# A change to a kernel

A Trainium2 kernel in raw Bass. Each change is traced through the code before it is run; then its result is given, and at the end why.

## The inputs

The reference program's inputs, by name, type and shape:

~~~text
x: float32 [6250, 256]
src: int32 [100000]
dst: int32 [100000]
L0_gnn_W_self: float32 [256, 256]
L0_gnn_W_neigh: float32 [256, 256]
L0_gnn_b: float32 [256]
L0_ffn_gamma: float32 [256]
L0_ffn_beta: float32 [256]
L0_ffn_Wr: float32 [256, 8]
L0_ffn_br: float32 [8]
L0_ffn_W1: float32 [8, 256, 512]
L0_ffn_b1: float32 [8, 512]
L0_ffn_W2: float32 [8, 512, 256]
L0_ffn_b2: float32 [8, 256]
~~~

## The kernel

This version passes the check below. Parts that the changes do not touch are left out, as marked.

~~~python
from contextlib import ExitStack
import concourse.bass as bass
from concourse import mybir
P = 128
F32 = mybir.dt.float32
I32 = mybir.dt.int32
ALU = mybir.AluOpType
ACT = mybir.ActivationFunctionType
AX = mybir.AxisListType
EPS = 1e-5
GT = 4
# ... lines 12 to 17 stand in the diff
    NB = NP // P
    NT = src.shape[1]
    NG = NT // GT
    NI = NG // GS
    DK = D // P
    NE, _, H = w1.shape
    HK = H // P
    R = D + 2
    NJ = (2 * NP + NE * (P - 1)) // P
# ... lines 27 to 33 stand in the diff
        def sem(name):
            return ctx.enter_context(nc.semaphore(name))
        bank = [ctx.enter_context(nc.psum_tensor(f"bank{i}", [P, 512], F32)) for i in range(8)]
        res = sb("res", [P, NB, D])
        w2_sb = res[:, :, :].rearrange("p b d -> p (b d)")[:, 0:HK * NE * D].rearrange("p (k e d) -> p k e d", k=HK, e=NE)
# ... lines 39 to 43 left out
        agg = sb("agg", [P, NB + 1, R])
        ring = sb("ring", [P, GS * GT, R])
        pool_a = ring[:, :, :].rearrange("p a r -> p (a r)")
        onehot = sb("onehot", [P, GS, GT, P])
        onehot_flat = onehot[:, :, :, :].rearrange("p a b c -> p (a b c)")
# ... lines 49 to 53 left out
        gb_sb = sb("gb_sb", [P, 2, DK])
        ident = sb("ident", [P, P])
        upper = sb("upper", [P, P])
        ones = sb("ones", [P, P])
        zrow = sb("zrow", [P, 1, R])
# ... lines 59 to 69 stand in the diff
        in_first = sb("in_first", [P, NG])
        base_f = in_first[0:1, :]
        in_second = sb("in_second", [P, NG])
        n_missed = sb("n_missed", [P, 2])
        missed_i = sb("missed_i", [1, 1], I32)
        stats = sb("stats", [P, NB, 6])
        mv = sb("mv", [P, NB, 2])
        rstd = sb("rstd", [P, NB])
        nmr = sb("nmr", [P, NB])
        stage = [sb("stage", [P, D]), onehot_flat[:, 2 * D:3 * D]]
        stage_t = [onehot_flat[:, s * D:(s + 1) * D].rearrange("p (k t) -> p k t", k=DK) for s in range(2)]
        stage_f = sb("stage_f", [P, DK, P])
# ... lines 82 to 91 left out
        stats_flat = stats[:, :, :].rearrange("p b s -> p (b s)")
        v1 = stats_flat[:, 2 * NB:3 * NB]
        v2 = sb("v2", [P, NB])
        i1 = stats_flat[:, 3 * NB:4 * NB]
        p1 = sb("p1", [P, NB])
# ... lines 97 to 118 stand in the diff
        x_in = [sem(f"x_in{c}") for c in range(LC_N)]
        w2_in = sem("w2_in")
        w1_in = sem("w1_in")
        b2_in = sem("b2_in")
        consts = sem("consts")
        zeroed = sem("zeroed")
        agg_zero = sem("agg_zero")
        ring_ones = sem("ring_ones")
        var_ready = sem("var_ready")
        root_ready = sem("root_ready")
# ... lines 129 to 135 stand in the diff
        miss_bc = sem("miss_bc")
        miss_ready = sem("miss_ready")
        idx_ready = sem("idx_ready")
        gathered = [sem(f"gathered{q}") for q in range(GS)]
        hot_ready = sem("hot_ready")
        summed = [sem(f"summed{q}") for q in range(GS)]
        added = [sem(f"added{q}") for q in range(GS)]
        f_staged = sem("f_staged")
        f_turned = sem("f_turned")
        f_copied = sem("f_copied")
        f_product = sem("f_product")
# ... lines 147 to 150 left out
        m_sum = sem("m_sum")
# ... lines 152 to 154 left out
        n_turned = [sem(f"n_turned{s}") for s in range(2)]
        n_copied = [sem(f"n_copied{s}") for s in range(2)]
        n_product = [sem(f"n_product{s}") for s in range(2)]
        x1_ready = [sem(f"x1_ready{s}") for s in range(2)]
        st1_ready = sem("st1_ready")
        z_ready = sem("z_ready")
        st2_ready = sem("st2_ready")
        xn_ready = sem("xn_ready")
# ... lines 163 to 176 stand in the diff
        xt_ready = sem("xt_ready")
        h_done = sem("h_done")
        h_biased = sem("h_biased")
# ... lines 180 to 183 left out
        y_ready = sem("y_ready")
        y_free = sem("y_free")
        y_biased = sem("y_biased")
        y_added = sem("y_added")
        chain = sem("chain")
        gate = sem("gate")
        gate_pe = sem("gate_pe")
        gate_act = sem("gate_act")
        block = ctx.enter_context(nc.Block())
# ... lines 193 to 199 stand in the diff
            for c in range(LC_N):
                s = slice(c * LC, (c + 1) * LC)
                sp.dma_start(res[:, s, :], x_v[:, s, :]).then_inc(x_in[c], 16)
            sp.dma_start(src_sb[:, :], src).then_inc(src_in, 16)
            sp.dma_start(ws_sb[:, :, :], w_self.rearrange("(k p) n -> p k n", p=P)).then_inc(small_in, 16)
            sp.dma_start(wn_sb[:, :, :], w_neigh.rearrange("(k p) n -> p k n", p=P)).then_inc(small_in, 16)
            sp.dma_start(bg_sb[:, :], b_gnn).then_inc(small_in, 16)
            sp.dma_start(wr_sb[:, :, :], w_r.rearrange("(k p) n -> p k n", p=P)).then_inc(small_in, 16)
            sp.dma_start(br_sb[:, :], b_r.broadcast_to([P, NE])).then_inc(small_in, 16)
            sp.dma_start(gb_sb[:, 0, :], gamma).then_inc(small_in, 16)
            sp.dma_start(gb_sb[:, 1, :], beta).then_inc(small_in, 16)
            for c in range(LC_N):
# ... lines 212 to 222 stand in the diff
                sp.dma_start(w1_sb[:, k, :, :], w1[:, k * P:(k + 1) * P, :].rearrange("e p h -> p e h")).then_inc(w1_in, 16)
            sp.dma_start(b1_sb, b1.broadcast_to([P, NE * H]).rearrange("p (e h) -> p e h", e=NE)).then_inc(w1_in, 16)
            sp.wait_ge(deg_ready, 1)
            sp.dma_start(b2_sb, b2.broadcast_to([P, NE * D]).rearrange("p (e d) -> p e d", e=NE)).then_inc(b2_in, 16)
            sp.dma_start(out[NP:NP + P, :], zrow[:, 0, 0:D]).then_inc(x1_out, 16)
            sp.wait_ge(st1_ready, NB + 1)
            for c in range(LC_N):
                s = slice(c * LC, (c + 1) * LC)
                sp.dma_start(out_v[:, s, :], res[:, s, :]).then_inc(x1_out, 16)
            sp.wait_ge(z_ready, NB)
# ... lines 233 to 268 stand in the diff
                    pool.wait_ge(idx_ready, GS * i + q + 1)
                    pool.wait_ge(summed[q], i + 1)
                    pool.sem_inc(gate, 1)
                    for t in range(GT):
                        pool.indirect_dma_start(ring[:, q * GT + t, 0:D], None, table,
                                                bass.IndirectOffsetOnAxis(idx[:, q, t:t + 1], 0)).then_inc(gathered[q], 16)
            pool.wait_ge(miss_ready, 1)
            n_miss = pool.value_load(missed_i[0:1, 0:1], min_val=0, max_val=NT * P)
            for q in range(GS):
                pool.wait_ge(summed[q], NI + 1)
            with pool.If(n_miss > 0):
                with pool.Fori(0, NT) as t:
                    pool.wait_ge(m_sum, NB * t + 1)
                    pool.tensor_copy(idx[:, 0, 0:1], src_sb[:, bass.ds(t, 1)]).then_inc(m_idx, 1)
                    pool.wait_ge(m_idx, t + 1)
# ... lines 284 to 329 stand in the diff
                act.wait_ge(stats_ready, c + 1)
                for b in range(c * LC, (c + 1) * LC):
                    act.activation(feat[:, b, :], res[:, b, :], ACT.Identity, bias=nmr[:, b:b + 1],
                                   scale=rstd[:, b:b + 1]).then_inc(feat_ready, 1)
            act.wait_ge(feat_ready, NB)
            act.wait_ge(src_in, 16)
            with act.Fori(0, NI) as i:
                for q in range(GS):
                    act.wait_ge(summed[q], i + 1)
                    act.copy(idx[:, q, :], src_sb[:, bass.ds(i * GS * GT + q * GT, GT)]).then_inc(idx_ready, 1)
# ... lines 340 to 349 stand in the diff
                act.wait_ge(n_turned[s], n + 1)
                act.activation(stage[s][:, :], agg[:, bass.ds(b, 1), 0:D], ACT.Copy, scale=rstd[:, bass.ds(b, 1)]).then_inc(n_staged[s], 1)
            def mean_turned(n, s):
                act.wait_ge(n_turned[s], n + 2)
                act.wait_ge(n_product[s], n + 1)
                act.copy(stage_t[s], bank[s][:, 0:D].rearrange("p (k t) -> p k t", k=DK)).then_inc(n_copied[s], 1)
# ... lines 356 to 362 left out
            root(0, NB, LC_N + 1)
            act.wait_ge(st1_ready, NB + 1)
            with act.Fori(0, NB) as b:
                act.activation(agg[:, bass.ds(b, 1), 0:D], res[:, bass.ds(b, 1), :], ACT.Identity,
# ... lines 367 to 378 stand in the diff
            def hidden_turned(j):
                act.wait_ge(gt_done, j + 1)
                if not isinstance(j, int) or j > 0:
                    act.wait_ge(y_done, j)
                act.copy(ht, bank[2][:, :].rearrange("p (k t) -> p k t", k=HK)).then_inc(ht_ready, 1)
            gelu(0)
            hidden_turned(0)
            with act.Fori(1, NJ) as j:
                gelu(j)
# ... lines 388 to 394 stand in the diff
            pe.matmul(bank[6][:, 0:NG], ones[0:1, :], base_f, start=True, stop=True).then_inc(base_bc, 1)
            pe.wait_ge(miss_sum, 1)
# ... lines 397 to 404 stand in the diff
                for q in range(GS):
                    pe.wait_ge(hot_ready, GS * i + q + 1)
                    pe.wait_ge(gathered[q], 16 * GT * (i + 1))
                    pe.wait_ge(added[q], i + 1)
                    for t in range(GT):
                        last = pe.matmul(bank[q][:, 0:D + 1], onehot[:, q, t, :], ring[:, q * GT + t, 0:D + 1],
# ... lines 411 to 424 left out
            with pe.If(n_miss > 0):
                with pe.Fori(0, NT) as t:
                    pe.wait_ge(m_gathered, 16 * (t + 1))
                    pe.sem_inc(gate_pe, 1)
                    with pe.Fori(0, NB) as w:
                        pe.wait_ge(m_hot, NB * t + w + 1)
                        pe.wait_ge(m_add, NB * t + w + 1)
                        pe.matmul(bank[0][:, 0:D + 1], onehot[:, 0, 0, :], ring[:, 0, 0:D + 1],
                                  start=True, stop=True).then_inc(m_sum, 1)
# ... lines 434 to 442 stand in the diff
                                     start=(k == 0), stop=(k == DK - 1))
                last.then_inc(done[s], 1)
            for turns, products in (((n_staged, n_copied, n_turned), (n_copied, x1_ready, wn_sb, D, n_product)),
                                    ((r_staged, r_copied, r_turned), (r_copied, logit_ready, wr_sb, NE, r_product))):
# ... lines 447 to 450 left out
                    turn_block(i + 1, 0, *turns)
                    product(i, 1, *products)
                product(NB // 2, 0, *products)
# ... lines 454 to 460 stand in the diff
            def expert_of(j):
                return pe.value_load(expert_i[0:1, bass.ds(j, 1)], min_val=0, max_val=NE - 1)
            def turn_rows(j, n, s):
                pe.wait_ge(row_in[s], 16 * (n + 1))
# ... lines 465 to 472 stand in the diff
                for k in range(DK):
                    last = pe.matmul(bank[1][:, :], xt[s][:, k, :], w1_sb[:, k, bass.ds(e, 1), :], start=(k == 0), stop=(k == DK - 1))
                last.then_inc(h_done, 1)
            def turn_hidden(j):
                pe.wait_ge(gelu_done, j + 1)
                if not isinstance(j, int) or j > 0:
                    pe.wait_ge(ht_ready, j)
# ... lines 480 to 502 stand in the diff
                for s in range(XS):
# ... lines 504 to 514 stand in the diff
                dve.sem_inc(s, 1)
            links = [0]
            def link(ins):
                links[0] += 1
                ins.then_inc(chain, 1)
                dve.wait_ge(chain, links[0])
# ... lines 521 to 528 left out
            for c in range(LC_N):
                dve.wait_ge(x_in[c], 16)
                for b in range(c * LC, (c + 1) * LC):
                    last = dve.bn_stats(stats[:, b, :], res[:, b, :])
                link(last)
                for b in range(c * LC, (c + 1) * LC):
                    last = dve.bn_aggr(mv[:, b, :], stats[:, b, :])
                link(last)
                scale_and_shift(c * LC, (c + 1) * LC, c + 1).then_inc(stats_ready, 1)
            dve.wait_ge(base_bc, 1)
            dve.wait_ge(consts, 7)
            link(dve.tensor_copy(base_i[:, :], bank[6][:, 0:NG]))
            by_group = inside[:, :].rearrange("p (g t) -> p g t", t=GT)
# ... lines 542 to 559 stand in the diff
            link(dve.tensor_scalar(in_first[:, :], in_second[:, :], -1.0, 1.0, ALU.mult, ALU.add))
            dve.wait_ge(miss_bc, 1)
            dve.tensor_copy(missed_i[:, :], bank[7][0:1, 0:1]).then_inc(miss_ready, 1)
            dve.wait_ge(agg_zero, 1)
# ... lines 564 to 570 stand in the diff
                blk = dve.value_load(block_i[0:1, bass.ds(g, 1)], min_val=0, max_val=NB - 1)
                dve.wait_ge(summed[q], i + 2)
                if q:
                    dve.wait_ge(added[q - 1], i + 2)
                else:
                    dve.wait_ge(added[GS - 1], i + 1)
                for n, mask in ((0, in_first), (1, in_second)):
                    a = agg[:, bass.ds(blk + n, 1), 0:D + 1].rearrange("p o d -> p (o d)")
# ... lines 579 to 589 stand in the diff
                dve.tensor_tensor(r, r, bank[5][:, 0:D], ALU.add).then_inc(res_added, 1)
            n_miss = dve.value_load(missed_i[0:1, 0:1], min_val=0, max_val=NT * P)
            dve.wait_ge(added[GS - 1], NI + 1)
            with dve.If(n_miss > 0):
                with dve.Fori(0, NT) as t:
                    with dve.Fori(0, NB) as w:
                        dve.wait_ge(m_sum, NB * t + w + 1)
# ... lines 597 to 619 left out
            for b in range(NB):
                last = dve.bn_aggr(mv[:, b, :], stats[:, b, :])
            link(last)
            scale_and_shift(0, NB, LC_N + 1).then_inc(st1_ready, 1)
            with dve.Fori(0, NB) as b:
                dve.wait_ge(z_ready, b + 1)
                dve.bn_stats(stats[:, bass.ds(b, 1), :].rearrange("p o d -> p (o d)"),
                             agg[:, bass.ds(b, 1), 0:D].rearrange("p o d -> p (o d)")).then_inc(st2_ready, 1)
            dve.wait_ge(st2_ready, NB)
            for b in range(NB):
# ... lines 630 to 652 stand in the diff
            def over_e(t):
                return t.unsqueeze(2).broadcast_to([P, NB, NE])
            iota_e = iota[:, 0:NE].unsqueeze(1).broadcast_to([P, NB, NE])
# ... lines 656 to 666 left out
            link(dve.tensor_tensor(both, choice1, choice2, ALU.add))
            dve.tensor_tensor(v2[:, :], v2[:, :], v1, ALU.subtract).then_inc(chosen, 1)
            dve.wait_ge(chosen, 2)
            dve.tensor_scalar(v1, p2[:, :], 1.0, None, ALU.add).then_inc(chosen, 1)
# ... lines 671 to 676 stand in the diff
            for e in range(NE):
                last = dve.tensor_tensor_scan(incl[:, :, e], ones_b, total[:, :, e], 0.0, ALU.mult, ALU.add)
            link(last)
            link(dve.tensor_scalar(tiles_i[:, :], incl[:, NB - 1, :], float(P - 1), None, ALU.add))
# ... lines 681 to 685 left out
            link(dve.tensor_tensor(work, work, bank[6][:, 0:BE].rearrange("p (b e) -> p b e", e=NE), ALU.add))
            link(dve.scalar_tensor_tensor(out=work, in0=offset[:, :].unsqueeze(1).broadcast_to([P, NB, NE]), scalar=float(P),
                                          in1=work, op0=ALU.mult, op1=ALU.add))
            for k, choice in ((0, choice1), (1, choice2)):
# ... lines 690 to 704 stand in the diff
                return dve.value_load(expert_i[0:1, bass.ds(j, 1)], min_val=0, max_val=NE - 1)
            def rows_turned(j, s):
                dve.wait_ge(t_done, j + 1)
                for k in range(DK):
                    last = dve.tensor_scalar(xt[s][:, k, :], bank[0][:, k * P:(k + 1) * P], gb_sb[:, 0, k:k + 1],
                                             gb_sb[:, 1, k:k + 1], ALU.mult, ALU.add)
# ... lines 711 to 741 stand in the diff
                dve_step(j, j % XS)
            with dve.Fori(2, NJ // XS - 1) as i:
                for s in range(XS):
# ... lines 745 to 753 stand in the diff
    import concourse.bacc as bacc
    from concourse.bass_utils import run_bass_kernel_spmd
    n, d = x.shape
    lc = LC * P
# ... lines 758 to 782 left out
~~~

## The check

Each version is built for the chip and then run in the instruction-level simulator with its race detector on. The run must end, and the outputs must be finite and agree with the reference within bounds. A version can fail by a data race, a semaphore race, a deadlock, NaN or inf, wrong values, a read of memory that it has not written, or a refusal by the build. The simulator fills memory that was never written with NaN and refuses most reads of bytes that still belong to an earlier tile. The race detector takes semaphore waits and drains, with what follows from them, as order. Queue order serves between TensorE's matmuls and transposes, except in the row-tile case below; on another engine it does not order a compute instruction's write after an earlier compute instruction's read, whatever the distance. It also counts as data races, when nothing orders them, two engines on one PSUM bank and 32-partition quadrant, reads included; two matmuls from different row tiles of one tiling mode into one bank and quadrant; and two Pool instructions in which different Q7 cores both read or both write the same 16 partitions, the cores being counted from each operand's start partition. A wait on an engine's compute instruction covers its earlier compute instructions. Most reads of SBUF or PSUM bytes last written under another tensor's name are refused, padding included.

## Change 1, to the kernel above

~~~diff
--- before.py
+++ after.py
@@ -12,6 +12,7 @@
 GS = 4
 LC = 7
 XS = 3
+LM = 7
 LOWEST = -3.0e38
 def build(nc, x, src, dst, w_self, w_neigh, b_gnn, gamma, beta, w_r, b_r, w1, b1, w2, b2, out):
     NP, D = x.shape
@@ -27,7 +28,7 @@
     LC_N = NB // LC
     assert NB % LC == 0 and NG % GS == 0 and NI == NB and NJ % XS == 0 and NB * NE <= 512
     table = nc.dram_tensor("feature_table", [NP, D], F32, kind="Internal").ap()
-    slots = nc.dram_tensor("slot_rows", [NJ * P, R], F32, kind="Internal").ap()
+    rows_tab = nc.dram_tensor("expert_rows", [NP + P, R], F32, kind="Internal").ap()
     with ExitStack() as ctx:
         def sb(name, shape, dt=F32):
             return ctx.enter_context(nc.sbuf_tensor(name, shape, dt))
@@ -59,11 +60,13 @@
         iota = sb("iota", [P, P])
         iota_p = sb("iota_p", [P, 1])
         node_no = sb("node_no", [P, NB])
+        empty_no = sb("empty_no", [P, 1])
         src_sb = sb("src_sb", [P, NT], I32)
         idx = sb("idx", [P, GS, GT], I32)
         dst_i = sb("dst_i", [P, NT], I32)
         inside = sb("inside", [P, NT])
-        target = sb("target", [P, NT])
+        target_all = sb("target", [P, NT + GT])
+        target = target_all[:, 0:NT]
         missed = sb("missed", [P, NT])
         base_i = sb("base_i", [P, NG], I32)
         block_i = sb("block_i", [1, NG], I32)
@@ -97,22 +100,34 @@
         p2 = sb("p2", [P, NB])
         slot_f = stats_flat[:, 0:2 * NB].rearrange("p (k b) -> p k b", k=2)
         slot_i = sb("slot_i", [P, 2, NB], I32)
+        part_i = sb("part_i", [P, 2, NB], I32)
+        slot_row = stats_flat[:, 4 * NB:6 * NB]
+        slot_tile = in_second[:, 0:2 * NB]
+        signed_no = in_second[:, 2 * NB:4 * NB]
         tiles_i = sb("tiles_i", [P, NE], I32)
         tiles_f = sb("tiles_f", [P, NE])
         tiles_c = sb("tiles_c", [P, NE])
         offset = sb("offset", [P, NE])
         reach = onehot_flat[0:1, 0:NJ * NE].rearrange("p (j e) -> p j e", e=NE)
-        iota_j = sb("iota_j", [1, NJ])
         expert_f = in_first[0:1, 0:NJ]
+        hots = onehot_flat[:, 0:2 * LM * P].rearrange("p (s m c) -> p s m c", s=2, m=LM)
+        picks = pool_a[:, NE * D:NE * D + 2 * LM * NJ].rearrange("p (s m j) -> p s m j", s=2, m=LM)
+        of_slot = target[:, 0:NJ]
+        is_empty = target[:, NJ:2 * NJ]
+        of_choice = inside[:, 0:2 * NJ].rearrange("p (j k) -> p j k", k=2)
+        node_i = base_i[:, 0:NJ]
         b2_sb = pool_a[:, 0:NE * D].rearrange("p (e d) -> p e d", e=NE)
-        row = [agg[:, s, :] for s in range(XS)]
-        y_out = [agg[:, XS + s, 0:D] for s in range(XS)]
-        xt = [agg[:, 2 * XS + s, 0:D].rearrange("p (k t) -> p k t", k=DK) for s in range(XS)]
-        row_tail = [sb(f"row_tail{s}", [P, R - D]) for s in range(XS)]
+        behind = res[:, :, :].rearrange("p b d -> p (b d)")[:, HK * NE * D:]
+        row = [behind[:, s * R:(s + 1) * R] for s in range(XS)]
+        y_out = [behind[:, XS * R + s * D:XS * R + (s + 1) * D] for s in range(XS)]
+        xt = [behind[:, XS * (R + D) + s * D:XS * (R + D) + (s + 1) * D].rearrange("p (k t) -> p k t", k=DK) for s in range(XS)]
+        weight = [sb(f"weight{s}", [P, 2]) for s in range(XS)]
         row_id = [sb(f"row_id{s}", [P, 1], I32) for s in range(XS)]
+        add_id = [sb(f"add_id{s}", [P, 1], I32) for s in range(XS)]
         hid = pool_a[:, NE * D:NE * D + H]
         ht = pool_a[:, NE * D + H:NE * D + 2 * H].rearrange("p (k t) -> p k t", k=HK)
-        assert NE * D + 2 * H <= GS * GT * R and 3 * XS <= NB
+        assert NE * D + max(2 * H, 2 * LM * NJ) <= GS * GT * R and HK * NE * D + XS * (R + 2 * D) <= NB * D
+        assert 2 * NJ <= NT and (2 * NB) % (2 * LM) == 0 and NJ <= P
         small_in = sem("small_in")
         dst_in = sem("dst_in")
         src_in = sem("src_in")
@@ -129,7 +144,6 @@
         stats_ready = sem("stats_ready")
         feat_ready = sem("feat_ready")
         table_out = sem("table_out")
-        slots_zero = sem("slots_zero")
         base_ready = sem("base_ready")
         base_bc = sem("base_bc")
         miss_sum = sem("miss_sum")
@@ -163,14 +177,20 @@
         r_staged = [sem(f"r_staged{s}") for s in range(2)]
         r_turned = [sem(f"r_turned{s}") for s in range(2)]
         r_copied = [sem(f"r_copied{s}") for s in range(2)]
+        r_copied_act = [sem(f"r_copied_act{s}") for s in range(2)]
         r_product = [sem(f"r_product{s}") for s in range(2)]
         logit_ready = [sem(f"logit_ready{s}") for s in range(2)]
         x1_out = sem("x1_out")
         chosen = sem("chosen")
         counted = sem("counted")
-        plan_ready = sem("plan_ready")
-        scattered = sem("scattered")
-        p2_set = sem("p2_set")
+        rows_done = sem("rows_done")
+        rows_out = sem("rows_out")
+        picks_ready = [sem(f"picks_ready{s}") for s in range(2)]
+        picked = [sem(f"picked{s}") for s in range(2)]
+        lists_summed = sem("lists_summed")
+        lists_ready = sem("lists_ready")
+        id_set = sem("id_set")
+        weight_set = sem("weight_set")
         row_in = [sem(f"row_in{s}") for s in range(XS)]
         row_free = sem("row_free")
         t_done = sem("t_done")
@@ -193,7 +213,7 @@
         def rows(t):
             return t.rearrange("(b p) d -> p b d", p=P)
         x_v, table_v, out_v = rows(x), rows(table), rows(out[0:NP, :])
-        slots_v = slots.rearrange("(j p) r -> j p r", p=P)
+        rows_v = rows(rows_tab[0:NP, :])
         @block.sync
         def _(sp):
             sp.dma_start(dst_i[:, :], dst).then_inc(dst_in, 16)
@@ -212,11 +232,8 @@
                 s = slice(c * LC, (c + 1) * LC)
                 sp.wait_ge(feat_ready, (c + 1) * LC)
                 sp.dma_start(table_v[:, s, :], feat[:, s, :]).then_inc(table_out, 16)
-            sp.wait_ge(zeroed, 3)
-            NZ = NJ // 7
-            for c in range(7):
-                sp.dma_start(slots.rearrange("(c j p) r -> c p j r", p=P, c=7)[c],
-                             zrow[:, :, :].broadcast_to([P, NZ, R])).then_inc(slots_zero, 16)
+            sp.wait_ge(zeroed, 1)
+            sp.dma_start(rows_tab[NP:NP + P, :], zrow[:, 0, :]).then_inc(rows_out, 16)
             sp.wait_ge(f_staged, NB)
             sp.wait_ge(table_out, 16 * LC_N)
             for k in range(DK):
@@ -233,36 +250,26 @@
             sp.wait_ge(x1_out, 16 * (LC_N + 1))
             for k in range(HK):
                 sp.dma_start(w2_sb[:, k, :, :], w2[:, k * P:(k + 1) * P, :].rearrange("e p d -> p e d")).then_inc(w2_in, 16)
-            sp.wait_ge(scattered, 2 * 16 * NB)
-            def load_row(j, s):
-                sp.dma_start(row[s], slots_v[bass.ds(j, 1), :, :].rearrange("o p r -> (o p) r")).then_inc(row_in[s], 16)
-            for s in range(XS):
-                load_row(s, s)
-            with sp.Fori(1, NJ // XS) as i:
-                for s in range(XS):
-                    sp.wait_ge(row_free, XS * i + s - XS + 1)
-                    load_row(XS * i + s, s)
-            for s in range(XS):
-                sp.wait_ge(row_in[s], 16 * (NJ // XS))
-            sp.wait_ge(y_added, 16 * NJ)
+            sp.wait_ge(rows_done, 1)
+            for c in range(LC_N):
+                s = slice(c * LC, (c + 1) * LC)
+                sp.dma_start(rows_v[:, s, :], agg[:, s, :]).then_inc(rows_out, 16)
+            sp.wait_ge(rows_out, 16 * (LC_N + 1))
         @block.gpsimd
         def _(pool):
             pool.memset(ones[:, :], 1.0).then_inc(consts, 1)
             pool.iota(iota[:, :], [[1, P]], base=0, channel_multiplier=0, allow_small_or_imprecise_dtypes=True).then_inc(consts, 1)
             pool.iota(iota_p[:, :], [[0, 1]], base=0, channel_multiplier=1, allow_small_or_imprecise_dtypes=True).then_inc(consts, 1)
-            pool.iota(node_no[:, :], [[P, NB]], base=0, channel_multiplier=1, allow_small_or_imprecise_dtypes=True).then_inc(consts, 1)
-            pool.iota(iota_j[:, :], [[1, NJ]], base=0, channel_multiplier=0, allow_small_or_imprecise_dtypes=True).then_inc(consts, 1)
+            pool.iota(node_no[:, :], [[P, NB]], base=1, channel_multiplier=1, allow_small_or_imprecise_dtypes=True).then_inc(consts, 1)
+            pool.iota(empty_no[:, :], [[0, 1]], base=NP + 1, channel_multiplier=1, allow_small_or_imprecise_dtypes=True).then_inc(consts, 1)
             pool.wait_ge(consts, 1)
             pool.affine_select(out=ident[:, :], in_=ones[:, :], compare_op=ALU.is_equal, fill=0.0,
                                base=0, pattern=[[-1, P]], channel_multiplier=1).then_inc(consts, 1)
             pool.affine_select(out=upper[:, :], in_=ones[:, :], compare_op=ALU.is_gt, fill=0.0,
                                base=0, pattern=[[1, P]], channel_multiplier=-1).then_inc(consts, 1)
-            pool.memset(zrow[:, :, 0:D + 1], 0.0).then_inc(zeroed, 1)
-            pool.iota(zrow[:, 0, D + 1:R], [[0, 1]], base=NP, channel_multiplier=1, allow_small_or_imprecise_dtypes=True).then_inc(zeroed, 1)
+            pool.memset(zrow[:, :, :], 0.0).then_inc(zeroed, 1)
             pool.memset(ring[:, :, D:D + 1], 1.0).then_inc(ring_ones, 1)
             pool.memset(agg[:, :, :], 0.0).then_inc(agg_zero, 1)
-            pool.wait_ge(agg_zero, 1)
-            pool.sem_inc(zeroed, 1)
             pool.wait_ge(table_out, 16 * LC_N)
             with pool.Fori(0, NI) as i:
                 for q in range(GS):
@@ -284,46 +291,52 @@
                     pool.sem_inc(gate, 1)
                     pool.indirect_dma_start(ring[:, 0, 0:D], None, table,
                                             bass.IndirectOffsetOnAxis(idx[:, 0, 0:1], 0)).then_inc(m_gathered, 16)
-            def staged(b, n, s):
-                pool.wait_ge(xn_ready, b + 1)
-                pool.wait_ge(r_turned[s], n + 1)
+            def copy_id(to, j, n):
+                pool.tensor_copy(to[:, :], node_i[:, bass.ds(j, 1)]).then_inc(id_set, 1)
+                pool.wait_ge(id_set, n)
                 pool.sem_inc(gate, 1)
-                pool.tensor_copy(stage[s][:, :], agg[:, bass.ds(b, 1), 0:D].rearrange("p o d -> p (o d)")).then_inc(r_staged[s], 1)
-            staged(0, 0, 0)
-            with pool.Fori(0, NB // 2) as i:
-                staged(2 * i + 1, i, 1)
-                staged(2 * i + 2, i + 1, 0)
-            pool.wait_ge(plan_ready, 1)
-            pool.wait_ge(slots_zero, 16 * 7)
-            for k in range(2):
-                if k == 1:
-                    pool.wait_ge(p2_set, 1)
-                for b in range(NB):
-                    pool.indirect_dma_start(slots, bass.IndirectOffsetOnAxis(slot_i[:, k, b:b + 1], 0),
-                                            agg[:, b, :], None).then_inc(scattered, 16)
-            pool.wait_ge(x1_out, 16 * (LC_N + 1))
-            def add_rows(j, s):
+            def gather_rows(j, s, n):
+                copy_id(row_id[s], j, n)
+                pool.indirect_dma_start(row[s], None, rows_tab, bass.IndirectOffsetOnAxis(row_id[s][:, :], 0)).then_inc(row_in[s], 16)
+            def add_rows(j, s, n):
+                copy_id(add_id[s], j, n)
                 pool.wait_ge(y_ready, j + 1)
                 pool.sem_inc(gate, 1)
-                pool.indirect_dma_start(out, bass.IndirectOffsetOnAxis(row_id[s][:, :], 0),
+                pool.indirect_dma_start(out, bass.IndirectOffsetOnAxis(add_id[s][:, :], 0),
                                         y_out[s], None, compute_op=ALU.add).then_inc(y_added, 16)
             def added_before(j):
                 pool.wait_ge(y_added, 16 * j)
                 pool.sem_inc(y_free, 1)
-            add_rows(0, 0)
-            for j in range(1, XS):
+            def pool_step(j, s, first=False):
+                if not first:
+                    added_before(j)
+                add_rows(j, s, 2 * j + XS + 2)
+                pool.wait_ge(row_free, j + 2)
+                gather_rows(j + XS + 1, (s + 1) % XS, 2 * j + XS + 3)
+            pool.wait_ge(lists_ready, 1)
+            pool.wait_ge(rows_out, 16 * (LC_N + 1))
+            pool.wait_ge(x1_out, 16 * (LC_N + 1))
+            for j in range(XS):
+                gather_rows(j, j, j + 1)
+            pool.wait_ge(row_free, 1)
+            gather_rows(XS, 0, XS + 1)
+            for j in range(XS):
+                pool_step(j, j, first=(j == 0))
+            with pool.Fori(1, NJ // XS - 2) as i:
+                for s in range(XS):
+                    pool_step(XS * i + s, s)
+            for j in range(NJ - 2 * XS, NJ - XS - 1):
+                pool_step(j, j % XS)
+            for j in range(NJ - XS - 1, NJ):
                 added_before(j)
-                add_rows(j, j)
-            with pool.Fori(1, NJ // XS) as i:
-                for s in range(XS):
-                    added_before(XS * i + s)
-                    add_rows(XS * i + s, s)
+                add_rows(j, j % XS, NJ + 1 + j)
+            pool.wait_ge(y_added, 16 * NJ)
         @block.scalar
         def _(act):
             def root(lo, hi, n):
                 act.wait_ge(var_ready, n)
                 act.activation(rstd[:, lo:hi], rstd[:, lo:hi], ACT.Sqrt).then_inc(root_ready, 1)
-            for s in (f_copied, *n_copied):
+            for s in (f_copied, *n_copied, *r_copied_act):
                 act.sem_inc(s, 1)
             for c in range(LC_N):
                 root(c * LC, (c + 1) * LC, c + 1)
@@ -340,10 +353,9 @@
                     if q == 0:
                         act.wait_ge(f_turned, i + 1)
                         act.copy(stage[0][:, :], feat[:, bass.ds(i, 1), :]).then_inc(f_staged, 1)
-                    if q == 1:
-                        act.wait_ge(f_turned, i + 2)
-                        act.wait_ge(f_product, i + 1)
-                        act.copy(stage_f[:, :, :], bank[4][:, 0:D].rearrange("p (k t) -> p k t", k=DK)).then_inc(f_copied, 1)
+                act.wait_ge(f_turned, i + 2)
+                act.wait_ge(f_product, i + 1)
+                act.copy(stage_f[:, :, :], bank[4][:, 0:D].rearrange("p (k t) -> p k t", k=DK)).then_inc(f_copied, 1)
             act.wait_ge(deg_ready, 1)
             act.wait_ge(f_product, NB + 1)
             def mean(b, n, s):
@@ -367,12 +379,25 @@
                                bias=nmr[:, bass.ds(b, 1)], scale=rstd[:, bass.ds(b, 1)]).then_inc(z_ready, 1)
             root(0, NB, LC_N + 2)
             act.wait_ge(st2_ready, NB + 1)
-            with act.Fori(0, NB) as b:
+            def normal_row(b, n, s):
                 z = agg[:, bass.ds(b, 1), 0:D]
+                act.wait_ge(r_staged[s], n + 1)
+                act.sem_inc(gate_act, 1)
                 act.activation(z, z, ACT.Identity, bias=nmr[:, bass.ds(b, 1)], scale=rstd[:, bass.ds(b, 1)]).then_inc(xn_ready, 1)
+            def turned_half(n, s):
+                act.wait_ge(r_turned[s], n + 2)
+                act.wait_ge(r_product[s], n + 1)
+                act.activation(stage_t[s][:, 0, :], bank[s][:, 0:P], ACT.Identity,
+                               bias=gb_sb[:, 1, 0:1], scale=gb_sb[:, 0, 0:1]).then_inc(r_copied_act[s], 1)
+            normal_row(0, 0, 0)
+            with act.Fori(0, NB // 2) as i:
+                normal_row(2 * i + 1, i, 1)
+                turned_half(i, 0)
+                normal_row(2 * i + 2, i + 1, 0)
+                turned_half(i, 1)
+            turned_half(NB // 2, 0)
             act.wait_ge(chosen, 1)
             act.activation(p2[:, :], v2[:, :], ACT.Exp).then_inc(chosen, 1)
-            act.wait_ge(plan_ready, 1)
             def gelu(j):
                 act.wait_ge(h_biased, j + 1)
                 act.activation(hid, hid, ACT.Gelu).then_inc(gelu_done, 1)
@@ -388,7 +413,7 @@
                 hidden_turned(j)
         @block.tensor
         def _(pe):
-            for s in (*summed, f_turned, f_product, m_sum, *n_turned, *n_product, *r_turned, *r_product):
+            for s in (*picked, *summed, f_turned, f_product, m_sum, *n_turned, *n_product, *r_turned, *r_product):
                 pe.sem_inc(s, 1)
             pe.wait_ge(consts, 7)
             pe.wait_ge(base_ready, 1)
@@ -397,8 +422,9 @@
             pe.matmul(bank[7][0:1, 0:1], n_missed[:, 0:1], ones[:, 0:1], start=True, stop=True).then_inc(miss_bc, 1)
             pe.wait_ge(small_in, 16 * 7)
             pe.wait_ge(ring_ones, 1)
-            def turn(to, block):
+            def turn(to, block, to_second=None):
                 for k in range(DK):
+                    to = to_second if k and to_second is not None else to
                     last = pe.transpose(to[:, k * P:(k + 1) * P], block[:, k * P:(k + 1) * P], ident[:, :])
                 return last
             with pe.Fori(0, NI) as i:
@@ -434,9 +460,13 @@
             def turn_block(n, s, staged, copied, turned):
                 pe.wait_ge(staged[s], n + 1)
                 pe.wait_ge(copied[s], n + 1)
-                turn(bank[s], stage[s]).then_inc(turned[s], 1)
+                if copied is r_copied:
+                    pe.wait_ge(r_copied_act[s], n + 1)
+                turn(bank[s], stage[s], bank[4 + s] if copied is r_copied else None).then_inc(turned[s], 1)
             def product(n, s, copied, used, weights, width, done):
                 pe.wait_ge(copied[s], n + 2)
+                if copied is r_copied:
+                    pe.wait_ge(r_copied_act[s], n + 2)
                 pe.wait_ge(used[s], n + 1)
                 for k in range(DK):
                     last = pe.matmul(bank[2 + s][:, 0:width], stage_t[s][:, k, :], weights[:, k, :],
@@ -454,7 +484,17 @@
             pe.wait_ge(chosen, 3)
             pe.matmul(bank[6][:, 0:BE], upper[:, :], missed[:, 0:BE], start=True, stop=True).then_inc(counted, 1)
             pe.matmul(bank[7][:, 0:BE], ones[:, :], missed[:, 0:BE], start=True, stop=True).then_inc(counted, 1)
-            pe.wait_ge(plan_ready, 1)
+            def zeros_product(**flags):
+                return pe.matmul(bank[4][:, 0:NJ], zrow[:, 0, 0:P], iota[:, 0:NJ], **flags)
+            pe.wait_ge(zeroed, 1)
+            zeros_product(start=True, stop=False)
+            with pe.Fori(0, NB // LM) as i:
+                for s in range(2):
+                    pe.wait_ge(picks_ready[s], i + 1)
+                    for m in range(LM):
+                        last = pe.matmul(bank[4][:, 0:NJ], hots[:, s, m, :], picks[:, s, m, :], start=False, stop=False)
+                    last.then_inc(picked[s], 1)
+            zeros_product(start=False, stop=True).then_inc(lists_summed, 1)
             pe.wait_ge(w1_in, 16 * (DK + 1))
             pe.wait_ge(w2_in, 16 * HK)
             pe.wait_ge(b2_in, 16)
@@ -465,8 +505,7 @@
                 if not isinstance(j, int) or j > 0:
                     pe.wait_ge(xt_ready, j)
                 turn(bank[0], row[s]).then_inc(t_done, 1)
-            def hidden(j, s):
-                e = expert_of(j)
+            def hidden(j, s, e):
                 pe.wait_ge(xt_ready, j + 1)
                 if not isinstance(j, int) or j > 0:
                     pe.wait_ge(h_biased, j)
@@ -480,23 +519,22 @@
                 for k in range(HK):
                     last = pe.transpose(bank[2][:, k * P:(k + 1) * P], hid[:, k * P:(k + 1) * P], ident[:, :])
                 last.then_inc(gt_done, 1)
-            def results(j):
-                e = expert_of(j)
+            def results(j, e):
                 pe.wait_ge(ht_ready, j + 1)
                 if not isinstance(j, int) or j > 0:
                     pe.wait_ge(y_biased, j)
                 for k in range(HK):
                     last = pe.matmul(bank[3][:, 0:D], ht[:, k, :], w2_sb[:, k, bass.ds(e, 1), :], start=(k == 0), stop=(k == HK - 1))
                 last.then_inc(y_done, 1)
-            def pe_step(j, n, s, peeled=False):
+            def pe_step(j, n, s):
+                e, e_before = expert_of(j), expert_of(j - 1)
                 turn_hidden(j - 1)
-                s1 = (s + 1) % XS
-                turn_rows(j + 1, n + (s + 1) // XS, s1)
-                hidden(j, s)
-                results(j - 1)
+                turn_rows(j + 1, n + (s + 1) // XS, (s + 1) % XS)
+                hidden(j, s, e)
+                results(j - 1, e_before)
             turn_rows(0, 0, 0)
             turn_rows(1, 0, 1)
-            hidden(0, 0)
+            hidden(0, 0, expert_of(0))
             for j in (1, 2):
                 pe_step(j, 0, j)
             with pe.Fori(1, NJ // XS - 1) as i:
@@ -504,11 +542,12 @@
                     pe_step(XS * i + s, i, s)
             for j in range(NJ - XS, NJ - 1):
                 pe_step(j, j // XS, j % XS)
+            e, e_before = expert_of(NJ - 1), expert_of(NJ - 2)
             turn_hidden(NJ - 2)
-            hidden(NJ - 1, (NJ - 1) % XS)
-            results(NJ - 2)
+            hidden(NJ - 1, (NJ - 1) % XS, e)
+            results(NJ - 2, e_before)
             turn_hidden(NJ - 1)
-            results(NJ - 1)
+            results(NJ - 1, e)
         @block.vector
         def _(dve):
             for s in (*added, res_added, m_add, *x1_ready, *logit_ready, *r_copied):
@@ -542,18 +581,18 @@
             link(dve.tensor_tensor(by_group, dst_i[:, :].rearrange("p (g t) -> p g t", t=GT),
                                    base_i[:, :].unsqueeze(2).broadcast_to([P, NG, GT]), ALU.subtract))
             link(dve.tensor_scalar(missed[:, :], inside[:, :], 0.0, None, ALU.is_ge))
-            link(dve.tensor_scalar(target[:, :], inside[:, :], float(P), None, ALU.is_lt))
-            link(dve.tensor_tensor(inside[:, :], missed[:, :], target[:, :], ALU.mult))
-            link(dve.tensor_scalar(target[:, :], inside[:, :], -1.0, 1.0, ALU.mult, ALU.add))
-            link(dve.tensor_reduce(n_missed[:, 0:1], target[:, :], AX.X, ALU.add))
+            link(dve.tensor_scalar(target, inside[:, :], float(P), None, ALU.is_lt))
+            link(dve.tensor_tensor(inside[:, :], missed[:, :], target, ALU.mult))
+            link(dve.tensor_scalar(target, inside[:, :], -1.0, 1.0, ALU.mult, ALU.add))
+            link(dve.tensor_reduce(n_missed[:, 0:1], target, AX.X, ALU.add))
             dve.sem_inc(miss_sum, 1)
-            link(dve.scalar_tensor_tensor(out=missed[:, :], in0=dst_i[:, :], scalar=1.0, in1=target[:, :],
+            link(dve.scalar_tensor_tensor(out=missed[:, :], in0=dst_i[:, :], scalar=1.0, in1=target,
                                           op0=ALU.add, op1=ALU.mult))
             link(dve.tensor_scalar(missed[:, :], missed[:, :], -1.0, None, ALU.add))
             link(dve.tensor_scalar(dst_i[:, :], dst_i[:, :], P - 1, None, ALU.bitwise_and))
-            link(dve.scalar_tensor_tensor(out=target[:, :], in0=dst_i[:, :], scalar=1.0, in1=inside[:, :],
+            link(dve.scalar_tensor_tensor(out=target, in0=dst_i[:, :], scalar=1.0, in1=inside[:, :],
                                           op0=ALU.add, op1=ALU.mult))
-            link(dve.tensor_scalar(target[:, :], target[:, :], -1.0, None, ALU.add))
+            link(dve.tensor_scalar(target, target, -1.0, None, ALU.add))
             link(dve.tensor_scalar(block_i[:, :], base_i[0:1, :], 7, None, ALU.arith_shift_right))
             link(dve.tensor_scalar(base_i[:, :], base_i[:, :], P - 1, None, ALU.bitwise_and))
             link(dve.tensor_scalar(in_second[:, :], base_i[:, :], iota_p[:, 0:1], None, ALU.is_gt))
@@ -564,7 +603,7 @@
             def one_hots(i, q):
                 dve.wait_ge(summed[q], i + 1)
                 dve.tensor_tensor(onehot[:, q, :, :], iota[:, :].unsqueeze(1).broadcast_to([P, GT, P]),
-                                  target[:, bass.ds(i * GS * GT + q * GT, GT)].unsqueeze(2).broadcast_to([P, GT, P]),
+                                  target_all[:, bass.ds(i * GS * GT + q * GT, GT)].unsqueeze(2).broadcast_to([P, GT, P]),
                                   ALU.is_equal).then_inc(hot_ready, 1)
             def add_sums(i, q):
                 g = i * GS + q
@@ -579,11 +618,13 @@
                     last = dve.scalar_tensor_tensor(out=a, in0=bank[q][:, 0:D + 1], scalar=mask[:, bass.ds(g, 1)],
                                                     in1=a, op0=ALU.mult, op1=ALU.add)
                 last.then_inc(added[q], 1)
+            dve.memset(target_all[:, NT:NT + GT], -1.0).then_inc(chain, 1)
+            links[0] += 1
+            dve.wait_ge(chain, links[0])
+            one_hots(0, 0)
             with dve.Fori(0, NI) as i:
-                one_hots(i, 0)
                 for q in range(GS):
-                    if q + 1 < GS:
-                        one_hots(i, q + 1)
+                    one_hots(i + (q + 1) // GS, (q + 1) % GS)
                     add_sums(i, q)
                 dve.wait_ge(f_product, i + 2)
                 r = res[:, bass.ds(i, 1), :].rearrange("p o d -> p (o d)")
@@ -630,23 +671,29 @@
                 last = dve.bn_aggr(mv[:, b, :], stats[:, b, :])
             link(last)
             scale_and_shift(0, NB, LC_N + 2).then_inc(st2_ready, 1)
+            def normal_block(b, n, s):
+                dve.wait_ge(r_turned[s], n + 1)
+                dve.tensor_scalar(stage[s][:, :], agg[:, bass.ds(b, 1), 0:D], rstd[:, bass.ds(b, 1)], nmr[:, bass.ds(b, 1)],
+                                  ALU.mult, ALU.add).then_inc(r_staged[s], 1)
             def turned(n, s):
                 dve.wait_ge(r_turned[s], n + 2)
                 dve.wait_ge(r_product[s], n + 1)
-                for k in range(DK):
-                    last = dve.tensor_scalar(stage_t[s][:, k, :], bank[s][:, k * P:(k + 1) * P], gb_sb[:, 0, k:k + 1],
-                                             gb_sb[:, 1, k:k + 1], ALU.mult, ALU.add)
-                last.then_inc(r_copied[s], 1)
+                dve.tensor_scalar(stage_t[s][:, 1, :], bank[4 + s][:, P:2 * P], gb_sb[:, 0, 1:2],
+                                  gb_sb[:, 1, 1:2], ALU.mult, ALU.add).then_inc(r_copied[s], 1)
             def logit_block(b, n, s):
                 dve.wait_ge(r_product[s], n + 2)
                 dve.tensor_tensor(inside[:, bass.ds(b * NE, NE)], bank[2 + s][:, 0:NE], br_sb[:, :],
                                   ALU.add).then_inc(logit_ready[s], 1)
-            turned(0, 0)
+            dve.wait_ge(st2_ready, NB + 1)
+            normal_block(0, 0, 0)
             with dve.Fori(0, NB // 2) as i:
+                normal_block(2 * i + 1, i, 1)
+                turned(i, 0)
+                logit_block(2 * i, i, 0)
+                normal_block(2 * i + 2, i + 1, 0)
                 turned(i, 1)
-                logit_block(2 * i, i, 0)
-                turned(i + 1, 0)
                 logit_block(2 * i + 1, i, 1)
+            turned(NB // 2, 0)
             logit_block(NB - 1, NB // 2, 0)
             dve.wait_ge(logit_ready[0], NB // 2 + 2)
             dve.wait_ge(logit_ready[1], NB // 2 + 1)
@@ -671,6 +718,9 @@
             dve.wait_ge(chosen, 3)
             link(dve.reciprocal(p1[:, :], v1))
             link(dve.tensor_tensor(p2[:, :], p2[:, :], p1[:, :], ALU.mult))
+            dve.wait_ge(xn_ready, NB)
+            dve.tensor_copy(agg[:, 0:NB, D], p1[:, :])
+            dve.tensor_copy(agg[:, 0:NB, D + 1], p2[:, :]).then_inc(rows_done, 1)
             dve.wait_ge(counted, 2)
             link(dve.tensor_copy(total, bank[7][:, 0:BE].rearrange("p (b e) -> p b e", e=NE)))
             ones_b = ones[:, 0:NB]
@@ -690,15 +740,36 @@
                 link(dve.tensor_tensor(total, choice, work, ALU.mult))
                 link(dve.tensor_reduce(slot_f[:, k, :], total, AX.X, ALU.add))
             link(dve.tensor_copy(slot_i[:, :, :], slot_f))
-            link(dve.tensor_tensor(reach, iota_j[:, :].unsqueeze(2).broadcast_to([1, NJ, NE]),
+            link(dve.tensor_tensor(reach, iota[0:1, 0:NJ].unsqueeze(2).broadcast_to([1, NJ, NE]),
                                    tiles_c[0:1, :].unsqueeze(1).broadcast_to([1, NJ, NE]), ALU.is_ge))
             link(dve.tensor_reduce(expert_f, reach, AX.X, ALU.add))
             link(dve.tensor_scalar(expert_i[:, :], expert_f, float(NE - 1), None, ALU.min))
-            dve.wait_ge(xn_ready, NB)
-            link(dve.tensor_copy(agg[:, 0:NB, D + 1], node_no[:, :]))
-            dve.tensor_copy(agg[:, 0:NB, D], p1[:, :]).then_inc(plan_ready, 1)
-            dve.wait_ge(scattered, 16 * NB)
-            dve.tensor_copy(agg[:, 0:NB, D], p2[:, :]).then_inc(p2_set, 1)
+            link(dve.tensor_scalar(part_i[:, :, :], slot_i[:, :, :], P - 1, None, ALU.bitwise_and))
+            link(dve.tensor_copy(slot_row, part_i[:, :, :].rearrange("p k b -> p (k b)")))
+            link(dve.tensor_scalar(slot_i[:, :, :], slot_i[:, :, :], 7, None, ALU.arith_shift_right))
+            link(dve.tensor_copy(slot_tile, slot_i[:, :, :].rearrange("p k b -> p (k b)")))
+            dve.tensor_copy(signed_no[:, 0:NB], node_no[:, :])
+            link(dve.tensor_scalar(signed_no[:, NB:2 * NB], node_no[:, :], -1.0, None, ALU.mult))
+            def pick(i, s):
+                m0 = 2 * LM * i + LM * s
+                dve.wait_ge(picked[s], i + 1)
+                dve.tensor_tensor(hots[:, s, :, :], iota[:, :].unsqueeze(1).broadcast_to([P, LM, P]),
+                                  slot_row[:, bass.ds(m0, LM)].unsqueeze(2).broadcast_to([P, LM, P]), ALU.is_equal)
+                for m in range(LM):
+                    last = dve.tensor_scalar(picks[:, s, m, :], iota[:, 0:NJ], slot_tile[:, bass.ds(m0 + m, 1)],
+                                             signed_no[:, bass.ds(m0 + m, 1)], ALU.is_equal, ALU.mult)
+                last.then_inc(picks_ready[s], 1)
+            with dve.Fori(0, NB // LM) as i:
+                for s in range(2):
+                    pick(i, s)
+            dve.wait_ge(lists_summed, 1)
+            link(dve.tensor_scalar(of_choice[:, :, 1], bank[4][:, 0:NJ], 0.0, None, ALU.is_lt))
+            link(dve.tensor_scalar(of_choice[:, :, 0], of_choice[:, :, 1], -1.0, 1.0, ALU.mult, ALU.add))
+            link(dve.tensor_copy(is_empty, bank[4][:, 0:NJ]))
+            link(dve.scalar_tensor_tensor(out=of_slot, in0=is_empty, scalar=-1.0, in1=is_empty, op0=ALU.mult, op1=ALU.max))
+            link(dve.tensor_scalar(is_empty, of_slot, 0.0, None, ALU.is_equal))
+            link(dve.scalar_tensor_tensor(out=of_slot, in0=is_empty, scalar=empty_no[:, 0:1], in1=of_slot, op0=ALU.mult, op1=ALU.add))
+            dve.tensor_scalar(node_i, of_slot, -1.0, None, ALU.add).then_inc(lists_ready, 1)
             dve.wait_ge(w1_in, 16 * (DK + 1))
             dve.wait_ge(b2_in, 16)
             def expert_of(j):
@@ -711,31 +782,33 @@
                 last.then_inc(xt_ready, 1)
                 if not isinstance(j, int) or j >= XS:
                     dve.wait_ge(y_ready, j - XS + 1)
-                dve.tensor_copy(row_tail[s][:, :], row[s][:, D:R]).then_inc(row_free, 1)
-            def hidden_bias(j):
-                e = expert_of(j)
+                dve.tensor_tensor(weight[s][:, :], row[s][:, D:R],
+                                  of_choice[:, bass.ds(j, 1), :].rearrange("p o k -> p (o k)"), ALU.mult).then_inc(row_free, 1)
+            def hidden_bias(j, e):
                 dve.wait_ge(h_done, j + 1)
                 if not isinstance(j, int) or j > 0:
                     dve.wait_ge(gt_done, j)
                 dve.tensor_tensor(hid, bank[1][:, :], b1_sb[:, bass.ds(e, 1), :].rearrange("p o h -> p (o h)"),
                                   ALU.add).then_inc(h_biased, 1)
-            def weighted(j, s):
-                e = expert_of(j)
+            def weighted(j, s, e):
+                dve.wait_ge(row_free, j + 1)
+                dve.tensor_tensor(weight[s][:, 0:1], weight[s][:, 0:1], weight[s][:, 1:2], ALU.add).then_inc(weight_set, 1)
                 dve.wait_ge(y_done, j + 1)
                 if not isinstance(j, int) or j >= XS:
                     dve.wait_ge(y_free, j - XS + 1)
-                dve.tensor_copy(row_id[s][:, :], row_tail[s][:, 1:2])
                 dve.tensor_tensor(y_out[s], bank[3][:, 0:D], b2_sb[:, bass.ds(e, 1), :].rearrange("p o d -> p (o d)"),
                                   ALU.add).then_inc(y_biased, 1)
                 dve.wait_ge(y_biased, j + 1)
-                dve.tensor_scalar(y_out[s], y_out[s], row_tail[s][:, 0:1], None, ALU.mult).then_inc(y_ready, 1)
+                dve.wait_ge(weight_set, j + 1)
+                dve.tensor_scalar(y_out[s], y_out[s], weight[s][:, 0:1], None, ALU.mult).then_inc(y_ready, 1)
             def dve_step(j, s):
+                e, e_before = expert_of(j), expert_of(j - 1)
                 rows_turned(j + 1, (s + 1) % XS)
-                hidden_bias(j)
-                weighted(j - 1, (s - 1) % XS)
+                hidden_bias(j, e)
+                weighted(j - 1, (s - 1) % XS, e_before)
             rows_turned(0, 0)
             rows_turned(1, 1)
-            hidden_bias(0)
+            hidden_bias(0, expert_of(0))
             for j in range(1, XS + 1):
                 dve_step(j, j % XS)
             for j in range(XS + 1, 2 * XS):
@@ -745,9 +818,10 @@
                     dve_step(XS * i + s, s)
             for j in range(NJ - XS, NJ - 1):
                 dve_step(j, j % XS)
-            hidden_bias(NJ - 1)
-            weighted(NJ - 2, (NJ - 2) % XS)
-            weighted(NJ - 1, (NJ - 1) % XS)
+            e, e_before = expert_of(NJ - 1), expert_of(NJ - 2)
+            hidden_bias(NJ - 1, e)
+            weighted(NJ - 2, (NJ - 2) % XS, e_before)
+            weighted(NJ - 1, (NJ - 1) % XS, e)
 def kernel(x, src, dst, L0_gnn_W_self, L0_gnn_W_neigh, L0_gnn_b, L0_ffn_gamma, L0_ffn_beta, L0_ffn_Wr, L0_ffn_br,
            L0_ffn_W1, L0_ffn_b1, L0_ffn_W2, L0_ffn_b2):
     import numpy as np
~~~

### Trace

1. Hunks in order.
 - Constants and DRAM: `LM = 7`; `slots` becomes `rows_tab` [NP+P, R].
 - SBUF: `empty_no`, `part_i`, `weight`, `add_id`, a padded `target_all`; new views `slot_row`, `slot_tile`, `signed_no`, `hots`, `picks`, `of_slot`, `is_empty`, `of_choice`, `node_i`. `row`, `y_out` and `xt` move from `agg` to `behind` in `res`.
 - Semaphores: `r_copied_act`, `rows_done`, `rows_out`, `picks_ready`, `picked`, `lists_*`, `id_set`, `weight_set`.
 - SP: one zero-row DMA, seven row DMAs, no slot loads. Pool: constants, no staging, gathers and adds by `node_i`.
 - ACT: the `stage_f` copy leaves the q loop; `normal_row` and `turned_half` are new. PE: router turn into banks s and 4+s, list matmuls in bank 4, earlier expert loads.
 - DVE: one-hots one ahead, `normal_block`, half of `turned`, `pick`, list decoding, weights.

2. Sizes. NT = 16·NB, NB is odd and a multiple of 7, and the old code cut NJ by 7. NB = 49, NE = 8, D = 256, H = 512, NJ = 105 fit all printed asserts and are used as numbers. `signed_no` ends at 196 = NG. `slot_row` ends at 294 = 6·NB. `picks` ends at 2048+1470 = 3518 of 4128. `hots` ends at 1792 of 2048. `behind` needs 2310 of 4352. Named SBUF grows by about 4 bytes per partition after `iota_j` and `row_tail` go. Lines 82 to 91, holding `expert_i` and work views, are unseen.

3. One-hots ahead. The order is (0,0), then (i,1), (i,2), (i,3), (i+1,0), matching PE's `hot_ready >= GS * i + q + 1`. The last call reads columns 784..787 of `target_all`, which has 788 and whose tail is memset to -1 before `one_hots(0, 0)`. It waits `summed[0] >= NI + 1`, which the pre-increment plus NI sums reach. Does its write of `onehot[:, 0]` race with the missed path? `dve.wait_ge(added[GS - 1], NI + 1)` waits on a later DVE instruction and covers it. ACT's `stage_t` writes come after `deg_ready`; its increment line is not printed.

4. ACT `stage_f` move. At trip i the idx copies for q = 2, 3 wait for sums of trip i-1. Among what those need are idx of i-1 and, through DVE's `f_product`, the copy of trip i-2; ACT has done both. The copy itself waits on `f_turned >= i + 2`, a turn PE makes with data staged at q = 0. No cycle appears; PE's lines 411 to 424 are left out.

5. Router loop. `normal_block(b, n, s)` waits `r_turned[s] >= n + 1`, and ACT overwrites `agg[b]` only after `r_staged[s] >= n + 1`. PE sends k = 0 to `bank[s]` and k = 1 to `bank[4 + s]`; ACT reads the first, DVE the second, so the readers never share a bank. `turn_block` waits both copy semaphores at n+1 and `product` both at n+2, each pre-incremented once.
 Up to the middle of the first trip: DVE stages block 0 before the loop and block 1 in it, and copies half 0; ACT does row 1 and half 0; product 0 runs; logit 0 frees `bank[2]`. Last trip, i = 23: block 48 with n = 24; afterwards `turned(24,0)` and logit 48 give `logit_ready[0]` = 26, as waited. PE's lines 447 to 450 are unseen.
 `gb_sb` reaches ACT through PE's `small_in` wait.

6. Is the operand form legal? `dve.tensor_scalar(stage[s][:, :], agg[:, bass.ds(b, 1), 0:D], ...)` pairs [P,D] with [P,1,D]. ACT's `act.copy(stage[0][:, :], feat[:, bass.ds(i, 1), :])` uses the same pairing and builds, but DVE calls elsewhere rearrange first. Element counts agree. The Trainium skill does not say whether the builder objects; this stays a small doubt.

7. Rows. DVE waits `xn_ready >= NB`, writes columns D and D+1, and the second copy increments `rows_done`. SP then reads `agg`, which nothing writes afterwards. `rows_out` totals 16·8 = 128, and Pool waits for all of it, so the gathers read landed rows. This agrees with the Trainium skill's DMA page: a dependent DMA must be issued after the first one's completion semaphore.

8. Lists. `pick` writes after `picked[s] >= i + 1` (pre-incremented), and PE waits `picks_ready[s] >= i + 1`. Seven trips of 14 give 98 columns; the first 49 carry +(node+1), the rest the negative. Bank 4 was last read by `turned(24,0)`, and product 24 waited for that. `zeros_product(start=True)` clears the bank's bits and writes zeros; the rest accumulate in the same 105 columns, the PSUM page's group rule. `zrow` is wholly memset and `zeroed` is waited.
 `reach` shares bytes with `hots`, but its reduce is linked earlier. Sign gives the choice, magnitude the node. An empty slot gives 0, then NP+1+p, then NP+p: distinct, in range, and its weights are zero.

9. Pool counts. Gathers 0..3 use `id_set` 1..4. Step j adds with 2j+5 and gathers row j+4 with 2j+6. Steps run 0..2, 3..98 (`Fori(1, 33)`), then 99 and 100; total 4 + 202 = 206. Does the tail's `NJ + 1 + j` fit? j = 101 gives 207, and j = 104 gives 210: exact. The last gather is row 104.

10. Buffer reuse. Row j+4 overwrites row j+1's slot after `row_free >= j + 2`, DVE's last read of row j+1; that read follows `t_done`, so PE is done too. `row_id[s]` is rewritten after the same wait, when its old gather has landed. `add_id[s]` is rewritten after `y_added >= 16 * j`. `y_out[s]` is rewritten after `y_free >= j - 2`, meaning scatters 0..j-3 landed.
 `weight[s]` is rewritten after `y_ready >= j - 2`, and its two dependent operations are split by `row_free` and `weight_set`. Reuse of `xt[s]` waits `t_done`, issued on PE after `hidden(j-3)`. At step j Pool has gathered through row j+3, while DVE needs row j+2 before `y_ready` j+1, so no cycle.

11. Removed waits. `plan_ready` is gone from ACT and PE. PE's expert loads now follow `picks_ready`, issued after the linked `expert_i` write. ACT's first GELU waits `h_biased`. Writes into `behind` come after Pool's `x1_out` wait, and `lists_ready` puts them after ACT's reads of `res`; `w2_sb` is disjoint from them.

12. Weighing. No certain fault was found. The riskiest new access is the rotating `row`/`row_id` reuse in `pool_step`, closed by `pool.wait_ge(row_free, j + 2)`. Remaining doubts are the mixed operand rank in step 6 and the unseen alias lines. The forecast is a pass.

Verdict before the run: it passes the check (chance of passing: 80 in 100).

### Result

The version passed the check.

## Why change 1 passed

A near version failed with a data race:

~~~text
RaceCondition: Single-core race (core 0)
READ(nmr) without proper synchronization with prior op WRITE(nmr) which is DVE instruction #1029, but this READ is only synchronized with DVE instructions through #1028.
Prior Instruction I-2408 : DVE TensorScalarPtr wait:S[chain]>=43 out=[dt.float32@nmr_set:[[49, 128], [1, 49]]] in=[dt.float32@mv_set:[[98, 128], [2, 49]], -1, dt.float32@rstd_set:[[49, 128], [1, 49]]] op0=AluOpType.mult reverse0=False op1=AluOpType.mult reverse1=False apply_transpose=False is_tensor_scalar_addr=False is_scalar_tensor_tensor=True is_tensor_tensor_scan=False negate_second_output=False  update:S[st2_ready]++1
[cut]
~~~

From that version to this one:

~~~diff
--- before.py
+++ after.py
@@ -423,6 +423,7 @@
             pe.wait_ge(small_in, 16 * 7)
             pe.wait_ge(ring_ones, 1)
-            def turn(to, block):
+            def turn(to, block, to_second=None):
                 for k in range(DK):
+                    to = to_second if k and to_second is not None else to
                     last = pe.transpose(to[:, k * P:(k + 1) * P], block[:, k * P:(k + 1) * P], ident[:, :])
                 return last
@@ -462,5 +463,5 @@
                 if copied is r_copied:
                     pe.wait_ge(r_copied_act[s], n + 1)
-                turn(bank[s], stage[s]).then_inc(turned[s], 1)
+                turn(bank[s], stage[s], bank[4 + s] if copied is r_copied else None).then_inc(turned[s], 1)
             def product(n, s, copied, used, weights, width, done):
                 pe.wait_ge(copied[s], n + 2)
@@ -678,5 +679,5 @@
                 dve.wait_ge(r_turned[s], n + 2)
                 dve.wait_ge(r_product[s], n + 1)
-                dve.tensor_scalar(stage_t[s][:, 1, :], bank[s][:, P:2 * P], gb_sb[:, 0, 1:2],
+                dve.tensor_scalar(stage_t[s][:, 1, :], bank[4 + s][:, P:2 * P], gb_sb[:, 0, 1:2],
                                   gb_sb[:, 1, 1:2], ALU.mult, ALU.add).then_inc(r_copied[s], 1)
             def logit_block(b, n, s):
@@ -684,4 +685,5 @@
                 dve.tensor_tensor(inside[:, bass.ds(b * NE, NE)], bank[2 + s][:, 0:NE], br_sb[:, :],
                                   ALU.add).then_inc(logit_ready[s], 1)
+            dve.wait_ge(st2_ready, NB + 1)
             normal_block(0, 0, 0)
             with dve.Fori(0, NB // 2) as i:
~~~

The place most easily broken is the first router block. `scale_and_shift(0, NB, LC_N + 2).then_inc(st2_ready, 1)` writes `nmr` on DVE. `normal_block(0, 0, 0)`, new on that same engine, then reads `nmr[:, bass.ds(b, 1)]` as a scalar operand. Its own wait, `dve.wait_ge(r_turned[s], n + 1)` with n = 0, is already met by PE's opening increment and says nothing about `nmr`.

`dve.wait_ge(st2_ready, NB + 1)` closes the gap. The 49 `bn_stats` increments plus this one make 50. The near version lacks the line. Its message names the write of `nmr`, DVE #1029 with `update:S[st2_ready]++1`, and a read synchronized only through #1028. The reader is cut off; it is likely `normal_block(0, 0, 0)`, because ACT already waits for 50.

The deciding rule is in the message and on the VectorE page of the Trainium skill: queue order does not make a same-engine read after write safe. The page measured a statistic used as the next op's scalar operand read stale.

The near version also left ACT reading `bank[s][:, 0:P]` and DVE `bank[s][:, P:2 * P]`, two engines on one bank. This version moves the second half to `bank[4 + s]`. The printed message does not report that conflict; a run with only the wait added is not shown.

On a chip. No chip run of this version is shown, and a pass in the simulator leaves that open.

The trace in hindsight. The forecast was right. Step 5 came nearest: it followed the router loop and closed the shared-bank risk with "the readers never share a bank", which is true. It quoted `normal_block`'s `r_turned` wait, and ACT's `r_staged` wait for the later overwrite of `agg[b]`, but never asked who orders DVE's read of `nmr` after `scale_and_shift`. The line `dve.wait_ge(st2_ready, NB + 1)` appears in no step, and step 12 named the `row` reuse in `pool_step` as the riskiest access instead.

The pass settles step 6's doubt: the builder accepts the [P,D] with [P,1,D] pairing. Steps 2, 3, 4, 5 and 12 noted left-out lines. The message's shape `[[49, 128], [1, 49]]` for `nmr` confirms step 2's NB = 49.

To carry over. When a change gives an engine a first read of a statistic that the same engine has just written, look for a completion wait between the two; a wait already held by another reader, here ACT's on `st2_ready`, does not cover it. When two engines split one PSUM tile and nothing orders their accesses, check that their halves lie in different banks or different 32-partition quadrants.
